# A change to a kernel

A Trainium2 kernel in raw Bass. Each change is traced through the code before it is run; then its result is given, and at the end why.

## The inputs

From the reference program:

~~~python
kernel_name = 'mk_metaformer_d2_conv_nchw128_0a6681'
~~~

The reference program's inputs, by name, type and shape:

~~~text
x: float32 [2, 128, 64, 64]
L0_conv_b1_offw: float32 [2, 128, 1, 1]
L0_conv_b1_offb: float32 [2]
L0_conv_b1_modw: float32 [1, 128, 1, 1]
L0_conv_b1_modb: float32 [1]
L0_conv_b1_regw: float32 [256, 128, 1, 1]
L0_conv_b1_gng: float32 [256]
L0_conv_b1_gnb: float32 [256]
L0_conv_b2_offw: float32 [2, 128, 1, 1]
L0_conv_b2_offb: float32 [2]
L0_conv_b2_modw: float32 [1, 128, 1, 1]
L0_conv_b2_modb: float32 [1]
L0_conv_b2_regw: float32 [256, 128, 1, 1]
L0_conv_b2_gng: float32 [256]
L0_conv_b2_gnb: float32 [256]
L0_conv_b3_offw: float32 [18, 128, 3, 3]
L0_conv_b3_offb: float32 [18]
L0_conv_b3_modw: float32 [9, 128, 3, 3]
L0_conv_b3_modb: float32 [9]
L0_conv_b3_regw: float32 [256, 128, 3, 3]
L0_conv_b3_gng: float32 [256]
L0_conv_b3_gnb: float32 [256]
L0_conv_b4_offw: float32 [98, 128, 7, 7]
L0_conv_b4_offb: float32 [98]
L0_conv_b4_modw: float32 [49, 128, 7, 7]
L0_conv_b4_modb: float32 [49]
L0_conv_b4_regw: float32 [256, 128, 7, 7]
L0_conv_b4_gng: float32 [256]
L0_conv_b4_gnb: float32 [256]
L0_conv_pool_w: float32 [256, 128, 1, 1]
L0_conv_pool_gng: float32 [256]
L0_conv_pool_gnb: float32 [256]
L0_conv_fuse_w: float32 [128, 1280, 1, 1]
L0_conv_fuse_gng: float32 [128]
L0_conv_fuse_gnb: float32 [128]
L0_ffn_router_w: float32 [128, 8]
L0_ffn_router_b: float32 [8]
L0_ffn_expert_w: float32 [8, 128, 128]
L0_ffn_expert_b: float32 [8, 128]
L1_conv_in_proj_w: float32 [512, 128]
L1_conv_dwconv_w: float32 [512, 1, 5, 5]
L1_conv_conv1d_w: float32 [256, 1, 4]
L1_conv_conv1d_b: float32 [256]
L1_conv_x_proj_w: float32 [40, 256]
L1_conv_dt_proj_w: float32 [256, 8]
L1_conv_dt_proj_b: float32 [256]
L1_conv_A_log: float32 [256, 16]
L1_conv_D: float32 [256]
L1_conv_out_proj_w: float32 [128, 256]
L1_conv_ca_fc1_w: float32 [16, 256]
L1_conv_ca_fc2_w: float32 [256, 16]
L1_conv_sa_conv_w: float32 [1, 2, 7]
L1_ffn_gate_w: float32 [64, 128]
L1_ffn_gate_b: float32 [64]
L1_ffn_weight1: float32 [64, 129, 512]
L1_ffn_weight2: float32 [64, 513, 128]
~~~

## The kernel

This version passes the check below. Parts that the changes do not touch are left out, as marked.

~~~python
from contextlib import ExitStack
import numpy as np
import concourse.bass as bass
from concourse import mybir
ALU = mybir.AluOpType
ACT = mybir.ActivationFunctionType
F32 = mybir.dt.float32
I32 = mybir.dt.int32
AX_X = mybir.AxisListType.X
P = 128
B = 2
H = W = 64
L = H * W
N = B * L
TILE = 128
TILES = N // TILE
TPG = 4
GROUPS = TILES // TPG
GPB = GROUPS // B
SPAN = TPG * TILE
O = 256
HALVES = O // P
BRANCHES = [("b4", 7), ("b3", 3), ("b1", 1), ("b2", 1)]
TAPS_OF = [k * k for _, k in BRANCHES]
TAPS = sum(TAPS_OF)
# ... lines 26 to 34 left out
    def __init__(self, eng, sem, base=0):
        self.eng, self.sem, self.base, self.n = eng, sem, base, 0
# ... lines 37 to 49 left out
    def sb(name, shape, dt=F32):
        return ctx.enter_context(nc.sbuf_tensor(f"{tag}_{name}", shape, dt))
    def pb(name, shape, dt=F32):
        return ctx.enter_context(nc.psum_tensor(f"{tag}_{name}", shape, dt))
    def sem(name):
        held.append(nc.alloc_semaphore(f"{tag}_{name}"))
        return held[-1]
# ... lines 57 to 59 left out
        _, _, sem = tools(nc, ctx, "id")
# ... lines 61 to 69 left out
def layer_norm(nc, tag, ident, x_dram, tok_sb, eps, chan_at=None):
    with ExitStack() as ctx:
        sb, pb, sem = tools(nc, ctx, tag)
# ... lines 73 to 82 left out
        loaded = [sem(f"loaded{s}") for s in range(2)]
# ... lines 84 to 96 left out
        def _(sp):
            for s in range(2):
                sp.dma_start(x_in[s][:], x_dram[0, :, s * SPAN:(s + 1) * SPAN]).then_inc(loaded[s], 16)
            for b in range(B):
                with sp.Fori(0, GPB // 2 - (1 if b == 0 else 0)) as i:
                    for s in range(2):
# ... lines 103 to 105 left out
                        sp.dma_start(x_in[s][:], x_dram[b, :, bass.ds(gl * SPAN, SPAN)]).then_inc(loaded[s], 16)
# ... lines 107 to 231 left out
def image_norm(nc, ident, d, table, t):
    x_dram, eps = d["x"], 1e-6
    with ExitStack() as ctx:
        sb, pb, sem = tools(nc, ctx, "ln0")
# ... lines 236 to 247 left out
        x_loaded = [sem(f"x_loaded{s}") for s in range(2)]
# ... lines 249 to 277 left out
        def _(pe):
            pe.sem_inc(back, 2)
            def turn(g, s):
                pe.wait_ge(x_loaded[s], (g + 2 - s) * 8)
# ... lines 282 to 341 left out
        def _(act):
            def load(b, gl, s):
                at = slice(gl * SPAN, (gl + 1) * SPAN) if isinstance(gl, int) else bass.ds(gl * SPAN, SPAN)
                nc.scalar.dma_start(x_in[s][:], x_dram[b, :, at]).then_inc(x_loaded[s], 16)
# ... lines 346 to 374 left out
def deformable(nc, ident, table, t, xp_dram, tap_w, y_dram, stats_sb, mean_sb):
# ... lines 376 to 391 left out
    with ExitStack() as ctx:
        sb, pb, sem = tools(nc, ctx, "df")
# ... lines 394 to 422 left out
        loaded = t.loaded
# ... lines 424 to 445 left out
        summed = sem("summed")
# ... lines 447 to 452 left out
        stored = [sem(f"stored{br}") for br in range(len(BRANCHES))]
# ... lines 454 to 456 left out
        def group_loop(eng, unit, after=lambda g, ring, tap: None):
# ... lines 458 to 472 left out
        def _(sp):
# ... lines 474 to 477 left out
            def load_tap(g, tap, pair):
                sp.wait_ge(multiplied, g * TAPS + tap + 3)
                at = slice(tap, tap + 1) if isinstance(tap, int) else bass.ds(tap, 1)
                sp.dma_start(tapw[pair][:].unsqueeze(1), tap_w[:, at, :]).then_inc(tap_loaded[pair], 16)
            def store(b, gl, br):
                at = slice(gl * SPAN, (gl + 1) * SPAN) if isinstance(gl, int) else bass.ds(gl * SPAN, SPAN)
                sp.wait_ge(acc_free, (b * GPB + gl) * len(BRANCHES) + br + 4)
                for h in range(HALVES):
                    sp.dma_start(y_dram[br][b, h, :, at], y_sb[br][:, h, :]).then_inc(stored[br], 16)
            def settle(b, gl, br):
                sp.wait_ge(stored[br], (b * GPB + gl + 1) * (16 * HALVES))
# ... lines 489 to 528 left out
        def _(pool):
            def unit(g, ring, use, tap, slot, pair):
                n = g * TAPS + tap
                pool.wait_ge(summed, n + 1)
# ... lines 533 to 541 left out
        def _(dve):
# ... lines 543 to 548 left out
            def unit(g, ring, use, tap, slot, pair):
# ... lines 550 to 566 left out
                dve.wait_ge(summed, n + SLOTS)
# ... lines 568 to 572 left out
                nc.vector.tensor_tensor(left, left, part_ps[:, :, 0, :], ALU.add).then_inc(paired, 1)
                nc.vector.tensor_tensor(part_ps[:, :, 1, :], corners[slot][:, :, 1, :], part_ps[:, :, 1, :],
                                        ALU.add).then_inc(paired, 1)
                dve.wait_ge(turned, n + 1)
                dve.wait_ge(paired, 2 * (n + 1))
                nc.vector.tensor_tensor(sampled[pair][:], left, part_ps[:, :, 1, :], ALU.add).then_inc(summed, 1)
# ... lines 579 to 611 left out
            def indices(c, ring):
# ... lines 613 to 625 left out
                v.tensor_tensor(index_sb[:, bass.ds(ring, 1)].rearrange("p o k j -> p (o j) k"),
                                rowi[:], first_of, ALU.add).then_inc(index_ready, 1)
# ... lines 628 to 675 left out
            for b in range(B):
                nc.vector.tensor_reduce(total[:, b:b + 1], t.xpad[:, b, HALO:HALO + H, HALO:HALO + W],
                                        mybir.AxisListType.XY, ALU.add).then_inc(reduced, 1)
            dve.wait_ge(reduced, B)
            nc.vector.tensor_scalar(mean_sb[:], total[:], 1.0 / L, None, ALU.mult).then_inc(averaged, 1)
# ... lines 681 to 691 left out
            dve.sem_inc(summed, SLOTS)
# ... lines 693 to 697 left out
        def _(pe):
# ... lines 699 to 726 left out
            def turn(g, tap, pair):
                n = g * TAPS + tap
                pe.wait_ge(operand, n + 1)
                pe.wait_ge(summed, n + SLOTS + 1)
# ... lines 731 to 751 left out
            for g in range(GROUPS):
                for tap in range(TAPS):
                    turn(g, tap, tap % 2)
                    for half, c in ((0, g + 2), (1, g + 1), (1, g + 2)):
# ... lines 756 to 758 left out
                        at = tap - TAPS if half == 1 and c == g + 2 else tap
# ... lines 760 to 768 left out
        def _(act):
# ... lines 770 to 797 left out
            def weigh(g, use, tap, slot):
                act.wait_ge(dealt, g * TAPS + tap + 1)
                act.wait_ge(gathered[slot], (use + 1) * (16 * TPG))
                for v in range(4):
                    if v == 2:
                        act.wait_ge(summed, g * TAPS + tap + SLOTS)
# ... lines 804 to 859 left out
def group_moments(nc, tag, average, mean, var, gamma, beta, scale, shift, cols, eps):
    with ExitStack() as ctx:
        sb, pb, sem = tools(nc, ctx, tag)
# ... lines 863 to 876 left out
        def _(pe):
            nc.tensor.matmul(ps[0][:, 0:cols], average[:], mean[:], start=True, stop=True).then_inc(averaged, 1)
            nc.tensor.matmul(ps[1][:, 0:cols], average[:], var[:], start=True, stop=True).then_inc(averaged, 1)
            pe.wait_ge(squared, 1)
            nc.tensor.matmul(ps[2][:, 0:cols], average[:], apart[:], start=True, stop=True).then_inc(averaged, 1)
# ... lines 882 to 886 left out
        def _(dve):
# ... lines 888 to 898 left out
            nc.vector.tensor_tensor(gvar[:], gvar[:], ps[2][:, 0:cols], ALU.add).then_inc(spread, 1)
# ... lines 900 to 909 left out
def mix_tokens(nc, d, ident, fused, scale_f, shift_f, x_dram, out_dram, norm_sb):
    E = EXPERTS
    RING = 6
    with ExitStack() as ctx:
        sb, pb, sem = tools(nc, ctx, "mx")
# ... lines 915 to 941 left out
        at = sb("at", [P, TPG, 2])
# ... lines 943 to 950 left out
        out_ps = pb("out_ps", [P, SPAN])
        expert_ps = [pb(f"expert_ps{s}", [P, E, P]) for s in range(2)]
        loaded = sem("loaded")
        cleared = sem("cleared")
        placed = sem("placed")
        x_loaded = [sem(f"x_loaded{r}") for r in range(RING)]
        active = sem("active")
# ... lines 958 to 973 left out
        gated = sem("gated")
# ... lines 975 to 980 left out
        mixed = sem("mixed")
        stored = [sem(f"stored{r}") for r in range(RING)]
        steps = sem("steps")
        block = ctx.enter_context(nc.Block())
        def cols(g):
            return slice(g * SPAN, (g + 1) * SPAN)
# ... lines 987 to 993 left out
        def _(sp):
            def load(g):
                r = g % RING
                if g >= RING:
                    sp.wait_ge(stored[r], 16 * (g // RING))
                    sp.wait_ge(turned2, g - RING + 1)
                sp.dma_start(x[r][:], pixels(x_dram, g)).then_inc(x_loaded[r], 16)
# ... lines 1001 to 1004 left out
            sp.dma_start(router_b[:], d["router_b"].broadcast_to([P, E])).then_inc(loaded, 16)
# ... lines 1006 to 1010 left out
            for g in range(GROUPS):
                sp.wait_ge(mixed, g + 1)
                sp.dma_start(pixels(out_dram, g), x[g % RING][:]).then_inc(stored[g % RING], 16)
                if g + RING - 1 < GROUPS:
                    load(g + RING - 1)
            for r in range(RING):
                sp.wait_ge(stored[r], 16 * len(range(r, GROUPS, RING)))
        @block.gpsimd
        def _(pool):
            for g in range(GROUPS):
                pool.wait_ge(x_loaded[g % RING], 16 * (g // RING + 1))
                pool.wait_ge(active, g + 1)
                nc.gpsimd.tensor_tensor(x[g % RING][:], x[g % RING][:], fused[:, cols(g)], ALU.add).then_inc(x_ready, 1)
        @block.tensor
        def _(pe):
# ... lines 1026 to 1047 left out
            def turn_mixed(g):
                pe.wait_ge(mixed, g + 1)
# ... lines 1050 to 1078 left out
            def turn_gate(g):
                pe.wait_ge(gated, g + 1)
                nc.tensor.transpose(small_ps[0:TPG * E, P:2 * P], gate[g % 2][:].rearrange("p j e -> p (j e)"),
                                    ident[:]).then_inc(gate_turned, 1)
            def add_bias(g):
                pe.wait_ge(gate_kept, g + 1)
                if g >= 1:
                    pe.wait_ge(mixed, g)
# ... lines 1087 to 1126 left out
        def _(act):
            act.wait_ge(cleared, 3)
            def activate(g):
                f = fused[:, cols(g)]
                nc.scalar.activation(f, f, ACT.Relu, bias=shift_f[:, g // GPB:g // GPB + 1],
                                     scale=scale_f[:, g // GPB:g // GPB + 1]).then_inc(active, 1)
# ... lines 1133 to 1142 left out
            def keep_norm(g):
                act.wait_ge(back2, g + 1)
                nc.scalar.activation(norm_sb[:, cols(g)], chan_ps[:], ACT.Copy).then_inc(norm_kept, 1)
# ... lines 1146 to 1173 left out
        def _(dve):
# ... lines 1175 to 1182 left out
            def weigh(g, j):
                t = g * TPG + j
                dve.wait_ge(gated, g + 1)
# ... lines 1186 to 1231 left out
            def shift(g):
                dve.wait_ge(routed, g + 1)
                own.done(v.tensor_tensor(logit[:], small_ps[:, 0:TPG * E].rearrange("p (j e) -> p j e", e=E),
                                         router_b[:].unsqueeze(1).broadcast_to([P, TPG, E]), ALU.add))
# ... lines 1236 to 1241 left out
            def rank(g):
                dve.wait_ge(exped, g + 1)
                own.done(v.tensor_reduce(total[:], ez[:], AX_X, ALU.add))
# ... lines 1245 to 1254 left out
                own.done(v.tensor_reduce(peak[:], top[:, :, 0:2], AX_X, ALU.add))
                own.settle()
                own.done(v.tensor_copy(at[:], top_at[:, :, 0:2]))
                own.done(v.reciprocal(peak[:], peak[:]))
                own.settle()
            def choose_two(g):
                mine = gate[g % 2]
                own.done(v.tensor_tensor(share[:], top[:, :, 0:2],
                                         peak[:].unsqueeze(2).broadcast_to([P, TPG, 2]), ALU.mult))
                numbers = number[:].unsqueeze(1).broadcast_to([P, TPG, E])
# ... lines 1265 to 1267 left out
                own.done(v.tensor_tensor(mine[:], numbers, every(at[:, :, 0]), ALU.is_equal))
                own.done(v.tensor_tensor(pick[:], numbers, every(at[:, :, 1]), ALU.is_equal))
# ... lines 1270 to 1273 left out
                v.tensor_tensor(mine[:], mine[:], pick[:], ALU.add).then_inc(gated, 1)
            def finish(g):
                dve.wait_ge(accumulated, TPG * (g + 1))
                v.tensor_tensor(x[g % RING][:], x[g % RING][:], out_ps[:], ALU.add).then_inc(mixed, 1)
# ... lines 1278 to 1302 left out
def fuse(nc, d, ident, y_dram, stats_sb, mean_sb, x_dram, out_dram, norm_sb):
    with ExitStack() as ctx:
        sb, pb, sem = tools(nc, ctx, "fu")
# ... lines 1306 to 1328 left out
        with ExitStack() as c2:
# ... lines 1330 to 1332 left out
            loaded = sem2("loaded")
# ... lines 1334 to 1350 left out
            def _(dve):
                own = Tally(dve, steps)
                own.done(nc.vector.memset(var[:], 0.0))
                cols = [(b, br, h) for b in range(B) for br in range(len(BRANCHES)) for h in range(HALVES)]
                for n, (b, br, h) in enumerate(cols):
                    own.done(nc.vector.bn_aggr(mvs[:, n, :], stats_sb[:, br, h, (1 + b * GPB) * 6:(1 + (b + 1) * GPB) * 6]))
                own.settle()
                for n, (b, br, h) in enumerate(cols):
# ... lines 1359 to 1369 left out
        with ExitStack() as c2:
# ... lines 1371 to 1378 left out
            active = sem2("active")
# ... lines 1380 to 1397 left out
            def _(act):
# ... lines 1399 to 1407 left out
                for b in range(B):
                    with act.Fori(0, GPB // 2) as i:
                        for s in range(2):
# ... lines 1411 to 1413 left out
                            for t in range(TERMS):
                                c = column(b, t // HALVES, t % HALVES)
                                nc.scalar.activation(y_in[s][t][:], y_in[s][t][:], ACT.Relu,
                                                     bias=shift[:, c:c + 1], scale=scale[:, c:c + 1])\
                                    .then_inc(active, 1)
# ... lines 1419 to 1422 left out
            def _(pe):
# ... lines 1424 to 1428 left out
                with pe.Fori(0, GROUPS // 2) as i:
                    for s in range(2):
                        g = 2 * i + s
                        pe.wait_ge(fused_done, g + 1)
                        for t in range(TERMS):
                            pe.wait_ge(active, g * TERMS + t + 1)
# ... lines 1435 to 1452 left out
        mix_tokens(nc, d, ident, fused, scale_f, shift_f, x_dram, out_dram, norm_sb)
class SampleTiles:
    def __init__(self, nc, ctx):
        sb, _, sem = tools(nc, ctx, "st")
# ... lines 1457 to 1463 left out
        self.loaded = sem("loaded")
# ... lines 1465 to 1475 left out
ZX = 2 * DI // P
# ... lines 1477 to 1485 left out
def project_and_filter(nc, d, ident, norm_sb, u_dram, total_sb, peak_sb, ztotal_sb, zpeak_sb):
# ... lines 1487 to 1493 left out
    RING = 8
# ... lines 1495 to 1498 left out
    with ExitStack() as ctx:
        sb, pb, sem = tools(nc, ctx, "dw")
# ... lines 1501 to 1511 left out
        loaded = sem("loaded")
# ... lines 1513 to 1521 left out
        stored = [sem(f"stored{s}") for s in range(4)]
# ... lines 1523 to 1538 left out
        def _(sp):
            sp.dma_start(in_w[:], d["in_w"]).then_inc(loaded, 16)
            sp.dma_start(dw_w[:], d["dw_w"]).then_inc(loaded, 16)
            for m in range(CHUNKS):
                blk, b, c = item(m)
                sp.wait_ge(filtered, m + 1)
                sp.dma_start(u_dram[blk, b, :, c * SPAN:(c + 1) * SPAN], u[m % 4][:]).then_inc(stored[m % 4], 16)
            for s in range(4):
                sp.wait_ge(stored[s], 16 * (CHUNKS // 4))
        @block.gpsimd
        def _(pool):
            for s in range(2):
                nc.gpsimd.memset(padded[s][:], 0.0).then_inc(cleared, 1)
            for m in range(CHUNKS):
# ... lines 1553 to 1555 left out
                for k in range(1, POOL_TAPS):
                    i = m * POOL_TAPS + k
                    pool.wait_ge(scaled_done, i + 1)
                    if k == 1:
                        nc.gpsimd.tensor_tensor(into, scaled[(i - 1) % RING][:], scaled[i % RING][:],
                                                ALU.add).then_inc(consumed, 2)
                    else:
                        pool.wait_ge(consumed, i)
                        nc.gpsimd.tensor_tensor(into, into, scaled[i % RING][:], ALU.add).then_inc(consumed, 1)
        @block.tensor
        def _(pe):
            pe.wait_ge(loaded, 32)
            pe.wait_ge(cleared, 2)
            def project(m):
# ... lines 1570 to 1572 left out
                nc.tensor.matmul(proj_ps[m % 2][:], in_w[:, blk * P:(blk + 1) * P],
                                 norm_sb[:, b * L + c * SPAN:b * L + (c + 1) * SPAN], start=True, stop=True)\
# ... lines 1575 to 1607 left out
        def _(act):
# ... lines 1609 to 1632 left out
            def add_up(m):
# ... lines 1634 to 1642 left out
                for j in range(TPG):
                    at = b * (TILES // B) + c * TPG + j
                    ins = nc.scalar.activation(junk[m % 2][:, j * P:(j + 1) * P], turn_ps[m % 2][:, j, :], ACT.Copy,
                                               accum_out=ztotal_sb[:, blk - ZX // 2, at:at + 1])
# ... lines 1647 to 1661 left out
        def _(dve):
# ... lines 1663 to 1665 left out
            def peak_z(m):
                blk, b, c = item(m)
                at = b * (TILES // B) + c * TPG
                dve.wait_ge(totalled, m + 1)
                v.tensor_reduce(zpeak_sb[:, blk - ZX // 2, at:at + TPG], turn_ps[m % 2][:], AX_X,
                                ALU.max).then_inc(peaked, 1)
            for first in range(0, CHUNKS, 2):
                both = (first, first + 1)
                for k, tap in enumerate(v_taps[:-1]):
                    for m in both:
# ... lines 1676 to 1681 left out
                        own.done(v.scalar_tensor_tensor(out=into, in0=rows_at(m, *tap), scalar=weight(m, tap),
                                                        in1=into, op0=ALU.mult, op1=ALU.add))
# ... lines 1684 to 1686 left out
                for m in both:
                    dve.wait_ge(steps, own.n - 1 if m == first else own.n - 1)
                    dve.wait_ge(consumed, (m + 1) * POOL_TAPS)
                    own.done(v.tensor_tensor(conv_ps[m % 4][:], conv_ps[m % 4][:], aside[m % 4][:], ALU.add))
                for m in both:
                    dve.wait_ge(steps, own.n - 1 if m == first else own.n)
                    dve.sem_inc(joined, 1)
                    if m >= 4:
                        dve.wait_ge(stored[m % 4], 16 * (m // 4))
                        dve.wait_ge(totalled, m - 3)
                    v.scalar_tensor_tensor(out=image(u[m % 4]), in0=rows_at(m, *v_taps[-1]),
                                           scalar=weight(m, v_taps[-1]), in1=image(conv_ps[m % 4]),
                                           op0=ALU.mult, op1=ALU.add).then_inc(filtered, 1)
# ... lines 1700 to 1708 left out
def attention(nc, d, ident, total_sb, peak_sb, ztotal_sb, zpeak_sb, conv1_sb, zs_dram, gate_dram):
    RED = DI // 16
    with ExitStack() as ctx:
        sb, pb, sem = tools(nc, ctx, "at")
# ... lines 1713 to 1728 left out
        loaded = sem("loaded")
# ... lines 1730 to 1740 left out
        summed = sem("summed")
# ... lines 1742 to 1745 left out
        def _(sp):
# ... lines 1747 to 1752 left out
            sp.dma_start(sides[:, half + L:], zeros[:]).then_inc(written, 16)
            sp.wait_ge(rows_done, 2)
            for k in range(2):
                for b in range(B):
                    t0 = b * (TILES // B)
                    sp.dma_start(zs_dram[k, b, half:half + L].rearrange("(t p) -> t p", p=P),
                                 rows[t0:t0 + TILES // B, k, :]).then_inc(written, 16)
            sp.wait_ge(written, 16 * (2 + 2 * B))
            for k in range(2):
                for b in range(B):
                    t0 = b * (TILES // B)
                    at = zs_dram[k, b]
                    src = bass.AP(tensor=at.tensor, offset=at.offset, ap=[[P, TILES // B], [1, P + SPATIAL - 1]])
                    sp.dma_start(window[t0:t0 + TILES // B, k, :], src).then_inc(windowed, 16)
            sp.wait_ge(gate_done, 1)
            sp.dma_start(gate_dram.rearrange("b (t p) -> (b t) p", p=P), gate[:]).then_inc(written, 16)
# ... lines 1769 to 1786 left out
        def _(act):
# ... lines 1788 to 1791 left out
            nc.scalar.activation(hidden[:].rearrange("p k b -> p (k b)"), ps[0][0:RED, 0:2 * B],
                                 ACT.Silu).then_inc(hidden_done, 1)
# ... lines 1794 to 1796 left out
            act.wait_ge(summed, 2 * SPATIAL)
            nc.scalar.activation(gate[:], acc[:], ACT.Sigmoid).then_inc(gate_done, 1)
        @block.vector
        def _(dve):
# ... lines 1801 to 1803 left out
            own.done(v.tensor_tensor(zmean[:], ztotal_sb[:, 0, :], ztotal_sb[:, 1, :], ALU.add))
# ... lines 1805 to 1807 left out
            for h in range(HALVES):
                own.done(v.tensor_reduce(pooled[:, h, 0, :], total_sb[:, h], AX_X, ALU.add))
                own.done(v.tensor_reduce(pooled[:, h, 1, :], peak_sb[:, h], AX_X, ALU.max))
            own.settle()
            v.tensor_scalar(pooled[:, :, 0, :], pooled[:, :, 0, :], 1.0 / L, None, ALU.mult).then_inc(pool_done, 1)
            dve.wait_ge(hidden_done, 1)
            v.tensor_tensor(both[:], hidden[:, 0, :], hidden[:, 1, :], ALU.add).then_inc(both_done, 1)
# ... lines 1815 to 1821 left out
            for n in range(2 * SPATIAL):
                k, tap = n // SPATIAL, n % SPATIAL
                src = window[:, k, tap:tap + P]
                if n == 0:
                    v.tensor_scalar(acc[:], src, spatial_w[:, 0:1], None, ALU.mult).then_inc(summed, 1)
                else:
                    dve.wait_ge(summed, n)
                    v.scalar_tensor_tensor(out=acc[:], in0=src, scalar=spatial_w[:, n:n + 1], in1=acc[:],
                                           op0=ALU.mult, op1=ALU.add).then_inc(summed, 1)
            own.settle()
def causal(nc, tag, d, b, u_dram, conv1_sb, xs_sb):
    with ExitStack() as ctx:
        sb, _, sem = tools(nc, ctx, tag)
        u = [sb(f"u{h}", [P, CONV1 - 1 + L]) for h in range(HALVES)]
        bias = sb("bias", [P, HALVES])
        loaded = [sem(f"loaded{h}") for h in range(HALVES)]
        cleared = sem("cleared")
        steps = sem("steps")
        summed = sem("summed")
        active = sem("active")
        PARTS = 4
        LP = L // PARTS
        block = ctx.enter_context(nc.Block())
        @block.sync
        def _(sp):
            for h in range(HALVES):
                sp.dma_start(u[h][:, CONV1 - 1:], u_dram[h, b]).then_inc(loaded[h], 16)
            sp.dma_start(bias[:], d["conv1_b"]).then_inc(loaded[0], 16)
        @block.vector
        def _(dve):
# ... lines 1852 to 1855 left out
            for h in range(HALVES):
                dve.wait_ge(loaded[h], 32 if h == 0 else 16)
                for k in range(CONV1):
                    for q in range(PARTS):
# ... lines 1860 to 1864 left out
                        else:
                            dve.wait_ge(steps, n - PARTS + 1)
                            ins = nc.vector.scalar_tensor_tensor(out=dst, in0=src, scalar=w, in1=dst,
                                                                 op0=ALU.mult, op1=ALU.add)
# ... lines 1869 to 1871 left out
        def _(act):
            act.wait_ge(loaded[0], 32)
            for h in range(HALVES):
                for q in range(PARTS):
                    act.wait_ge(steps, h * CONV1 * PARTS + (CONV1 - 1) * PARTS + q + 1)
                    part = xs_sb[:, h, q * LP:(q + 1) * LP]
                    nc.scalar.activation(part, part, ACT.Silu, bias=bias[:, h:h + 1]).then_inc(active, 1)
def step_sizes(nc, tag, d, b, ident, xs_sb, delta_sb, dut_sb, bt_sb, c_dram):
# ... lines 1880 to 1882 left out
    with ExitStack() as ctx:
        sb, pb, sem = tools(nc, ctx, tag)
# ... lines 1885 to 1899 left out
        loaded = sem("loaded")
# ... lines 1901 to 1903 left out
        stored = [sem(f"stored{s}") for s in range(2)]
# ... lines 1905 to 1915 left out
        def cols(c):
            return slice(c * SPAN, (c + 1) * SPAN)
        @block.sync
        def _(sp):
# ... lines 1920 to 1922 left out
            for c in range(GPB):
                sp.wait_ge(kept, c + 1)
                sp.dma_start(c_dram[b, :, cols(c)], low[c % 2][STATES:BC, :]).then_inc(stored[c % 2], 16)
            for s in range(2):
                sp.wait_ge(stored[s], 16 * (GPB // 2))
        @block.tensor
        def _(pe):
            pe.wait_ge(loaded, 16 * 3)
            def project(c):
                if c >= 1:
                    pe.wait_ge(kept, c)
                for h in range(HALVES):
                    m = nc.tensor.matmul(low_ps[0:BC + DT_RANK, :], xproj[:, h, :], xs_sb[:, h, cols(c)],
# ... lines 1936 to 1944 left out
            def turn(c):
# ... lines 1946 to 1949 left out
                for q in range(2):
                    if c >= 1:
                        pe.wait_ge(turn_kept, 2 * (c - 1) + q + 1)
                    for j in range(2):
                        at = (2 * q + j) * TILE
                        for h in range(HALVES):
                            t = nc.tensor.transpose(dut_ps[q][:, j, h * P:(h + 1) * P], du[c % 2][:, h, at:at + TILE],
# ... lines 1957 to 1968 left out
        def _(act):
            act.wait_ge(loaded, 16 * 3)
            act.wait_ge(one_set, 1)
            def keep_low(c):
                act.wait_ge(lowered, c + 1)
                if c >= 2:
                    act.wait_ge(spread, HALVES * (c - 1))
                    act.wait_ge(turned, 2 * (c - 1))
                    act.wait_ge(stored[c % 2], 16 * (c // 2))
# ... lines 1978 to 1994 left out
            def keep_turned(c):
                for q in range(2):
                    act.wait_ge(turned, 2 * c + q + 1)
                    at = c * TPG + 2 * q
                    nc.scalar.activation(dut_sb[:, at:at + 2, :], dut_ps[q][:], ACT.Copy).then_inc(turn_kept, 1)
# ... lines 2000 to 2012 left out
        def _(dve):
# ... lines 2014 to 2017 left out
            for c in range(GPB):
                s = c % 2
                for h in both:
                    dve.wait_ge(exped, HALVES * c + h + 1)
                    own.done(v.tensor_scalar(poly[h][:], e_sb[s][h][:], SERIES[0], SERIES[1], ALU.mult, ALU.add))
                for term in (0.0, *SERIES[2:]):
                    for h in both:
                        dve.wait_ge(steps, own.n - 1)
                        own.done(v.scalar_tensor_tensor(out=poly[h][:], in0=poly[h][:], scalar=term,
                                                        in1=e_sb[s][h][:], op0=ALU.add, op1=ALU.mult))
# ... lines 2028 to 2034 left out
                for h in both:
                    dve.wait_ge(steps, own.n - 1 + h)
                    v.scalar_tensor_tensor(out=delta_sb[:, h, cols(c)], in0=v_sb[s][h][:], scalar=0.0,
                                           in1=poly[h][:], op0=ALU.max, op1=ALU.add).then_inc(stepped, 1)
                if c >= 2:
                    dve.wait_ge(turned, 2 * (c - 1))
                for h in both:
                    dve.wait_ge(stepped, HALVES * c + h + 1)
                    v.tensor_tensor(du[s][:, h, :], delta_sb[:, h, cols(c)], xs_sb[:, h, cols(c)],
# ... lines 2044 to 2048 left out
def scan(nc, tag, d, b, ident, delta_sb, dut_sb, bt_sb, c_dram):
    CHUNKS = L // CHUNK
    LANES = STATES * HALVES
    RING = 4
    with ExitStack() as ctx:
        sb, pb, sem = tools(nc, ctx, tag)
# ... lines 2055 to 2065 left out
        loaded = sem("loaded")
# ... lines 2067 to 2087 left out
        def _(sp):
            sp.dma_start(a_log[:], d["a_log"]).then_inc(loaded, 16)
            def fetch(ch, n, s):
# ... lines 2091 to 2093 left out
                sp.dma_start(c_row[s][:], row.broadcast_to([P, CHUNK])).then_inc(c_loaded[s], 16)
# ... lines 2095 to 2130 left out
        def _(dve):
# ... lines 2132 to 2143 left out
            def advance(ch, n, s):
                k = ch * STATES + n
                for h in range(HALVES):
# ... lines 2147 to 2151 left out
                    v.tensor_tensor_scan(out=state[2 * s + h][:], data0=decay[2 * s + h][:], data1=drive_ps[h][:],
                                         initial=carry[:, bass.ds(n, 1), h], op0=ALU.mult,
                                         op1=ALU.add).then_inc(scanned, 1)
# ... lines 2155 to 2176 left out
                for j in range(TPC):
                    t = nc.tensor.transpose(drive_ps[h][:, j * TILE:(j + 1) * TILE],
                                            product[s][:, j, h * P:(h + 1) * P], ident[:])
                t.then_inc(turned, 1)
            def gather(ch, n, s, h):
                u = (ch * STATES + n) * HALVES + h
                first = isinstance(n, int) and n == 0
                last = isinstance(n, int) and n == STATES - 1
                pe.wait_ge(read_done, u + 1 + RING)
                if first and ch > 0:
                    pe.wait_ge(y_kept, (ch - 1) * HALVES + h + 1)
                for j in sorted(range(TPC), key=lambda j: last and j % 4 == 0):
                    opens, closes = first and j % 4 == 0, last and j % 4 == 0
                    m = nc.tensor.matmul(y_ps[h][:, j, :], read[2 * s + h][:, j * TILE:(j + 1) * TILE], ident[:],
                                         start=opens, stop=closes, is_transpose=True,
                                         skip_group_check=not (opens or closes))
                m.then_inc(added, 1)
            def step(ch, n, s):
                k = ch * STATES + n
                ends = isinstance(n, int) and n == STATES - 1 and ch == CHUNKS - 1
                if not ends:
                    turn(k + 1, 1 - s, 0)
                if not isinstance(n, int) or n > 0:
                    gather(ch, n - 1, 1 - s, 1)
                elif ch > 0:
                    gather(ch - 1, STATES - 1, 1, 1)
                if not ends:
                    turn(k + 1, 1 - s, 1)
                gather(ch, n, s, 0)
            for h in range(HALVES):
                turn(0, 0, h)
            for ch in range(CHUNKS):
                states(pe, ch, step)
            gather(CHUNKS - 1, STATES - 1, 1, 1)
def gate_and_project(nc, tag, d, b, ident, xs_sb, yt_sb, u_dram, gate_dram, x_dram, out_dram):
    with ExitStack() as ctx:
# ... lines 2213 to 2227 stand in the diff
        skipped = sem("skipped")
# ... lines 2229 to 2270 stand in the diff
                dve.wait_ge(turned, c + 1)
                if c >= 2:
                    dve.wait_ge(product, c - 1)
                for h in range(HALVES):
                    v.scalar_tensor_tensor(out=gated[s][:, h, :], in0=xs_sb[:, h, cols(c)], scalar=skip[:, h:h + 1],
# ... lines 2276 to 2286 stand in the diff
                if c + 1 < GPB:
                    weigh(c + 1)
                mix(c)
                if c >= 1:
                    finish(c - 1)
            finish(GPB - 1)
# ... lines 2293 to 2301 stand in the diff
            def turn(c):
                if c >= 2:
                    pe.wait_ge(skipped, HALVES * (c - 1))
                for h in range(HALVES):
                    for j in range(TPG):
                        t = nc.tensor.transpose(y_ps[c % 2][:, h, j * TILE:(j + 1) * TILE],
                                                yt_sb[:, c * TPG + j, h * P:(h + 1) * P], ident[:])
                t.then_inc(turned, 1)
            def project(c):
                s = c % 2
                pe.wait_ge(mixed, c + 1)
                if c >= 2:
                    pe.wait_ge(summed, c - 1)
                for h in range(HALVES):
                    m = nc.tensor.matmul(out_ps[s][:], out_w[:, h, :], gated[s][:, h, :],
                                         start=(h == 0), stop=(h == HALVES - 1))
                m.then_inc(product, 1)
            turn(0)
            turn(1)
            for c in range(GPB):
                project(c)
                if c + 2 < GPB:
                    turn(c + 2)
def convolutions(nc, d, ident, x2, x3):
    def scratch(name, shape):
        return nc.dram_tensor(name, shape, F32, kind="Internal").ap()
    y_dram = [scratch(f"y_{n}", [B, HALVES, P, L]) for n, _ in BRANCHES]
    u_dram = scratch("u", [ZX, B, P, L])
    zs_dram = scratch("zs", [2, B, L + SPATIAL - 1])
    gate_dram = scratch("gate", [B, L])
    c_dram = scratch("c", [B, STATES, L])
    with ExitStack() as ctx:
        sb, _, _ = tools(nc, ctx, "l1")
        conv1_sb = sb("conv1", [P, HALVES, B, CONV1])
        stats_sb = sb("stats", [P, len(BRANCHES), HALVES, (GROUPS + 1) * 6])
        mean_sb = sb("mean", [P, B])
        layer0_conv(nc, d, ident, y_dram, stats_sb, mean_sb)
        with ExitStack() as c1:
# ... lines 2340 to 2347 left out
            project_and_filter(nc, d, ident, norm_sb, u_dram, total_sb, peak_sb, ztotal_sb, zpeak_sb)
            attention(nc, d, ident, total_sb, peak_sb, ztotal_sb, zpeak_sb, conv1_sb, zs_dram, gate_dram)
        for b in range(B):
            sweep(nc)
            with ExitStack() as c1:
                sb1, _, _ = tools(nc, c1, f"l1i{b}")
                xs_sb = sb1("xs", [P, HALVES, L])
                causal(nc, f"ca{b}", d, b, u_dram, conv1_sb, xs_sb)
                dut_sb = sb1("dut", [P, TILES // B, DI])
                with ExitStack() as c2:
                    sb2, _, _ = tools(nc, c2, f"l1s{b}")
                    delta_sb = sb2("delta", [P, HALVES, L])
# ... lines 2360 to 2362 left out
                gate_and_project(nc, f"gp{b}", d, b, ident, xs_sb, dut_sb, u_dram, gate_dram, x2, x3)
    sweep(nc)
SPECIALISTS = 64
HIDDEN = 512
HCH = HIDDEN // P
EPG = 4
EGROUPS = SPECIALISTS // EPG
WSLOTS = 4
# ... lines 2371 to 2373 left out
def choose(nc, d, ident, norm_sb, tok_sb, chosen, pooled_sb, w1, w2, w_loaded):
    with ExitStack() as ctx:
        sb, pb, sem = tools(nc, ctx, "ch")
        gate_w = sb("gate_w", [P, B, P])
        gate_b = sb("gate_b", [P, 1])
        prob = sb("prob", [P, L])
        taken = sb("taken", [P, L])
# ... lines 2381 to 2388 left out
        loaded = sem("loaded")
# ... lines 2390 to 2405 left out
        def _(sp):
            sp.wait_ge(cleared, 1)
            for b in range(B):
                rows = slice(b * SPECIALISTS, (b + 1) * SPECIALISTS)
                sp.dma_start(gate_w[:, b, rows], d["gate_w"]).then_inc(loaded, 16)
                sp.dma_start(gate_b[rows, :], d["gate_b"]).then_inc(loaded, 16)
            for s in range(WSLOTS):
                expert_weights(sp, d, w1, w2, w_loaded, s, s)
        @block.tensor
        def _(pe):
            pe.wait_ge(loaded, 16 * 2 * B)
            with pe.Fori(0, GPB // 2) as i:
                for s in range(2):
                    c = 2 * i + s
                    pe.wait_ge(kept, c + 1)
                    for b in range(B):
                        m = nc.tensor.matmul(logit_ps[s][:], gate_w[:, b, :],
                                             norm_sb[:, bass.ds(b * L + c * SPAN, SPAN)],
# ... lines 2424 to 2482 left out
def specialists(nc, d, ident, pooled_sb, back_sb, w1, w2, w_loaded):
    ROWS = B * EPG
    with ExitStack() as ctx:
        sb, pb, sem = tools(nc, ctx, "sx")
# ... lines 2487 to 2494 left out
        out_ps = [pb(f"out_ps{s}", [P, EPG * P]) for s in range(2)]
# ... lines 2496 to 2501 left out
        active = sem("active")
# ... lines 2503 to 2508 left out
        def _(sp):
# ... lines 2510 to 2513 left out
            with sp.Fori(0, TURNS - 1) as i:
                for s in range(WSLOTS):
                    g = (i + 1) * WSLOTS + s
                    sp.wait_ge(second_done, g - WSLOTS + 1)
                    expert_weights(sp, d, w1, w2, w_loaded, g, s)
        @block.gpsimd
        def _(pool):
            pool.wait_ge(cleared, B + 1)
            for g in range(EGROUPS):
                pool.wait_ge(out_done, g + 3)
                for b in range(B):
                    at = b * SPECIALISTS + g * EPG
                    nc.gpsimd.dma_start(back_sb[b][at:at + EPG, :], out_sb[g % 2][b:b + 1, :]
# ... lines 2527 to 2530 left out
        def _(pe):
            def first(g, s, use):
                pe.wait_ge(w_loaded[s], (use + 1) * 32)
# ... lines 2534 to 2538 left out
            def turn(g, s):
                pe.wait_ge(pre_done, g + 3)
                pe.wait_ge(active, g + 1)
# ... lines 2542 to 2545 left out
            def second(g, s):
                pe.wait_ge(active, g + 3)
                pe.wait_ge(out_done, g + 1)
                for e in range(EPG):
                    for j in range(HCH):
                        m = nc.tensor.matmul(out_ps[s % 2][0:B, e * P:(e + 1) * P], hid[s % 2][:, j, e::EPG],
# ... lines 2552 to 2563 left out
        def _(dve):
# ... lines 2565 to 2575 left out
            def bias_first(g, s):
# ... lines 2577 to 2579 left out
                v.tensor_tensor(pre[s][:], hid_ps[s][0:ROWS, :], bias1[:, g, :], ALU.add).then_inc(pre_done, 1)
            def bias_second(g, s):
# ... lines 2582 to 2584 left out
                v.tensor_tensor(out_sb[s][:], out_ps[s][0:B, :], bias2[:, g * EPG * P:(g + 1) * EPG * P],
                                ALU.add).then_inc(out_done, 1)
# ... lines 2587 to 2592 left out
        def _(act):
            act.sem_inc(active, 2)
            for g in range(EGROUPS):
# ... lines 2596 to 2599 left out
                nc.scalar.activation(hid[s][:].rearrange("p j r -> p (j r)"), turn_ps[s][:, 0:HCH * ROWS],
                                     ACT.Gelu).then_inc(active, 1)
def give_back(nc, chosen, back_sb, x_dram, out_dram):
    with ExitStack() as ctx:
        sb, pb, sem = tools(nc, ctx, "gb")
        x = [sb(f"x{s}", [P, 2 * SPAN]) for s in range(4)]
        ps = [pb(f"ps{s}", [P, 2, SPAN]) for s in range(4)]
        loaded = [sem(f"loaded{s}") for s in range(4)]
        product = sem("product")
        summed = sem("summed")
        stored = sem("stored")
        block = ctx.enter_context(nc.Block())
        PARTS = L // (2 * SPAN)
        @block.sync
        def _(sp):
            for b in range(B):
                for q in range(PARTS):
                    n = b * PARTS + q
                    at = slice(q * 2 * SPAN, (q + 1) * 2 * SPAN)
                    if n >= 4:
                        m = n - 4
                        sp.wait_ge(summed, m + 1)
                        mb, mq = m // PARTS, m % PARTS
                        sp.dma_start(out_dram[mb, :, mq * 2 * SPAN:(mq + 1) * 2 * SPAN], x[m % 4][:])\
                            .then_inc(stored, 16)
                        sp.wait_ge(stored, 16 * (m + 1))
                    sp.dma_start(x[n % 4][:], x_dram[b, :, at]).then_inc(loaded[n % 4], 16)
            for m in range(B * PARTS - 4, B * PARTS):
                sp.wait_ge(summed, m + 1)
                mb, mq = m // PARTS, m % PARTS
                sp.dma_start(out_dram[mb, :, mq * 2 * SPAN:(mq + 1) * 2 * SPAN], x[m % 4][:]).then_inc(stored, 16)
            sp.wait_ge(stored, 16 * B * PARTS)
        @block.tensor
        def _(pe):
            for b in range(B):
                for q in range(PARTS):
                    n = b * PARTS + q
                    if n >= 4:
                        pe.wait_ge(summed, n - 3)
                    for k in range(2):
                        at = (2 * q + k) * SPAN
                        m = nc.tensor.matmul(ps[n % 4][:, k, :], back_sb[b][:], chosen[:, at:at + SPAN],
# ... lines 2642 to 2644 left out
        def _(dve):
            for n in range(B * PARTS):
                dve.wait_ge(loaded[n % 4], 16 * (n // 4 + 1))
                dve.wait_ge(product, n + 1)
                nc.vector.tensor_tensor(x[n % 4][:], x[n % 4][:], ps[n % 4][:].rearrange("p k n -> p (k n)"),
                                        ALU.add).then_inc(summed, 1)
def layer1_ffn(nc, d, ident, x3, out):
    with ExitStack() as ctx:
        sb, _, sem = tools(nc, ctx, "l1f")
        chosen = sb("chosen", [P, L])
# ... lines 2655 to 2658 left out
        w_loaded = [sem(f"w_loaded{s}") for s in range(WSLOTS)]
        with ExitStack() as c1:
# ... lines 2661 to 2665 left out
            choose(nc, d, ident, norm_sb, tok_sb, chosen, pooled_sb, w1, w2, w_loaded)
        specialists(nc, d, ident, pooled_sb, back_sb, w1, w2, w_loaded)
        give_back(nc, chosen, back_sb, x3, out)
def build(nc, d, out):
    x2, x3 = [nc.dram_tensor(f"x{n}", [B, P, L], F32, kind="Internal").ap() for n in (2, 3)]
    RETIRED.clear()
    with ExitStack() as ctx:
        sb, _, _ = tools(nc, ctx, "main")
# ... lines 2674 to 2684 left out
def shape_constants():
    token = np.arange(TILE)
    base = np.zeros((P, 2, TAPS), np.float32)
    at = 0
    for _, k in BRANCHES:
        for tap in range(k * k):
            base[:, 0, at] = token // W + tap // k - k // 2
            base[:, 1, at] = token % W + tap % k - k // 2
            at += 1
    rows = np.tile((2.0 * (np.arange(TILES) % (TILES // B))).astype(np.float32), (P, 1))
    return base, rows
def laid_out(i):
    i = {k: np.asarray(v) for k, v in i.items()}
    d = {"x": i["x"].reshape(B, P, L)}
    c = "L0_conv_"
    for name, key in (("b4", "ow4"), ("b3", "ow3"), ("b1", "ow1"), ("b2", "ow2")):
        cols = conv_columns(i[f"{c}{name}_offw"], i[f"{c}{name}_modw"])
        d[key] = cols if cols.shape[1] > 1 else cols[:, 0, 0]
# ... lines 2703 to 2715 left out
    at = np.arange(P)
    for name, size in (("average16", O // 16), ("average8", P // 16)):
        d[name] = ((at[:, None] // size == at[None] // size) / size).astype(np.float32)
# ... lines 2719 to 2739 left out
    d["skip"] = halves(i[m + "D"])
    d["out_w"] = halves(i[m + "out_proj_w"].T)
# ... lines 2742 to 2764 left out
~~~

## The check

Each version is built for the chip and then run in the instruction-level simulator with its race detector on. The run must end, and the outputs must be finite and agree with the reference within bounds. A version can fail by a data race, a semaphore race, a deadlock, NaN or inf, wrong values, a read of memory that it has not written, or a refusal by the build. The simulator fills memory that was never written with NaN and refuses most reads of bytes that still belong to an earlier tile.

## Change 1, to the kernel above

~~~diff
--- before.py
+++ after.py
@@ -2213,15 +2213,16 @@
         sb, pb, sem = tools(nc, ctx, tag)
         out_w = sb("out_w", [P, HALVES, P])
         skip = sb("skip", [P, HALVES])
-        att = [sb(f"att{s}", [P, SPAN]) for s in range(2)]
-        z = [sb(f"z{s}", [P, HALVES, SPAN]) for s in range(2)]
+        att = sb("att", [P, L])
+        z = sb("z", [P, HALVES, L])
         gated = [sb(f"gated{s}", [P, HALVES, SPAN]) for s in range(2)]
-        x = [sb(f"x{s}", [P, SPAN]) for s in range(3)]
+        x = sb("x", [P, L])
         y_ps = [pb(f"y_ps{s}", [P, HALVES, SPAN]) for s in range(2)]
         out_ps = [pb(f"out_ps{s}", [P, SPAN]) for s in range(2)]
         w_loaded = sem("w_loaded")
-        loaded = [sem(f"loaded{s}") for s in range(2)]
-        x_loaded = [sem(f"x_loaded{s}") for s in range(3)]
+        att_loaded = [sem(f"att_loaded{s}") for s in range(2)]
+        z_loaded = [sem(f"z_loaded{c}") for c in range(GPB)]
+        x_loaded = [sem(f"x_loaded{q}") for q in range(GPB // 2)]
         weighed = sem("weighed")
         active = sem("active")
         turned = sem("turned")
@@ -2229,42 +2230,41 @@
         mixed = sem("mixed")
         product = sem("product")
         summed = sem("summed")
-        stored = [sem(f"stored{s}") for s in range(3)]
+        stored = sem("stored")
         block = ctx.enter_context(nc.Block())
         def cols(c):
             return slice(c * SPAN, (c + 1) * SPAN)
         @block.sync
         def _(sp):
-            def load(c):
-                s = c % 2
-                if c >= 2:
-                    sp.wait_ge(mixed, c - 1)
-                sp.dma_start(att[s][:], gate_dram[b:b + 1, cols(c)].broadcast_to([P, SPAN])).then_inc(loaded[s], 16)
-                for h in range(HALVES):
-                    sp.dma_start(z[s][:, h, :], u_dram[HALVES + h, b, :, cols(c)]).then_inc(loaded[s], 16)
-                if c >= 3:
-                    sp.wait_ge(stored[c % 3], 16 * (c // 3))
-                sp.dma_start(x[c % 3][:], x_dram[b, :, cols(c)]).then_inc(x_loaded[c % 3], 16)
-            def store(c):
+            def load_z(c):
+                sp.dma_start(z[:, :, cols(c)], u_dram[HALVES:2 * HALVES, b, :, cols(c)].rearrange("h p n -> p h n"))\
+                    .then_inc(z_loaded[c], 16)
+            def load_x(q):
+                at = slice(2 * q * SPAN, 2 * (q + 1) * SPAN)
+                sp.dma_start(x[:, at], x_dram[b, :, at]).then_inc(x_loaded[q], 16)
+            load_z(0)
+            sp.dma_start(att[:, 0:SPAN], gate_dram[b:b + 1, 0:SPAN].broadcast_to([P, SPAN])).then_inc(att_loaded[0], 16)
+            sp.dma_start(skip[:], d["skip"]).then_inc(w_loaded, 16)
+            sp.dma_start(out_w[:], d["out_w"]).then_inc(w_loaded, 16)
+            load_z(1)
+            sp.dma_start(att[:, SPAN:], gate_dram[b:b + 1, SPAN:].broadcast_to([P, L - SPAN])).then_inc(att_loaded[1], 16)
+            load_x(0)
+            for c in range(2, GPB):
+                load_z(c)
+                if c % 2 == 1:
+                    load_x(c // 2)
+            for c in range(GPB):
                 sp.wait_ge(summed, c + 1)
-                sp.dma_start(out_dram[b, :, cols(c)], x[c % 3][:]).then_inc(stored[c % 3], 16)
-            load(0)
-            sp.dma_start(out_w[:], d["out_w"]).then_inc(w_loaded, 16)
-            sp.dma_start(skip[:], d["skip"]).then_inc(w_loaded, 16)
-            load(1)
-            for c in range(GPB):
-                if c + 2 < GPB:
-                    load(c + 2)
-                store(c)
-            for s in range(3):
-                sp.wait_ge(stored[s], 16 * len(range(s, GPB, 3)))
+                sp.dma_start(out_dram[b, :, cols(c)], x[:, cols(c)]).then_inc(stored, 16)
+            sp.wait_ge(stored, 16 * GPB)
         @block.vector
         def _(dve):
             v = nc.vector
             def weigh(c):
-                s = c % 2
-                dve.wait_ge(loaded[s], (c // 2 + 1) * 16 * (1 + HALVES))
-                v.tensor_tensor(z[s][:], z[s][:], att[s][:].unsqueeze(1).broadcast_to([P, HALVES, SPAN]),
+                dve.wait_ge(att_loaded[min(c, 1)], 16)
+                dve.wait_ge(z_loaded[c], 16)
+                v.tensor_tensor(z[:, :, cols(c)], z[:, :, cols(c)],
+                                att[:, cols(c)].unsqueeze(1).broadcast_to([P, HALVES, SPAN]),
                                 ALU.mult).then_inc(weighed, 1)
             def mix(c):
                 s = c % 2
@@ -2276,11 +2276,11 @@
                                            in1=y_ps[s][:, h, :], op0=ALU.mult, op1=ALU.add).then_inc(skipped, 1)
                 dve.wait_ge(active, c + 1)
                 dve.wait_ge(skipped, HALVES * (c + 1))
-                v.tensor_tensor(gated[s][:], z[s][:], gated[s][:], ALU.mult).then_inc(mixed, 1)
+                v.tensor_tensor(gated[s][:], z[:, :, cols(c)], gated[s][:], ALU.mult).then_inc(mixed, 1)
             def finish(c):
                 dve.wait_ge(product, c + 1)
-                dve.wait_ge(x_loaded[c % 3], 16 * (c // 3 + 1))
-                v.tensor_tensor(x[c % 3][:], x[c % 3][:], out_ps[c % 2][:], ALU.add).then_inc(summed, 1)
+                dve.wait_ge(x_loaded[c // 2], 16)
+                v.tensor_tensor(x[:, cols(c)], x[:, cols(c)], out_ps[c % 2][:], ALU.add).then_inc(summed, 1)
             weigh(0)
             dve.wait_ge(w_loaded, 32)
             for c in range(GPB):
@@ -2293,9 +2293,8 @@
         @block.scalar
         def _(act):
             for c in range(GPB):
-                s = c % 2
                 act.wait_ge(weighed, c + 1)
-                nc.scalar.activation(z[s][:], z[s][:], ACT.Silu).then_inc(active, 1)
+                nc.scalar.activation(z[:, :, cols(c)], z[:, :, cols(c)], ACT.Silu).then_inc(active, 1)
         @block.tensor
         def _(pe):
             pe.wait_ge(w_loaded, 32)
~~~

### Trace

1. The diff, hunk by hunk.
- Allocations: `att` goes from 2 x [P, SPAN] to [P, L]; `z` from 2 x [P, HALVES, SPAN] to [P, HALVES, L]; `x` from 3 x [P, SPAN] to [P, L]. `loaded[2]` becomes `att_loaded[2]` and `z_loaded[8]`. `x_loaded` goes from 3 to 4, and `stored` from 3 to 1.
- Sync block: ring loads with waits on `mixed` and `stored` become upfront loads without waits. The two per-half z DMAs become one rearranged DMA. Stores all increment `stored`.
- Vector block: `weigh`, `mix` and `finish` use `cols(c)` slices and the new semaphores.
- Scalar block: Silu on `z[:, :, cols(c)]`.
- `gated`, `y_ps`, `out_ps` and the PE block are untouched.

2. Constants. L = 4096, N = 8192, TILES = 64, GROUPS = 16, GPB = 8, SPAN = 512, HALVES = 2. DI is 256, since `ZX = 2 * DI // P` must cover u_dram blocks 0 to 3 (two for the convolution, two for z). The q index of `x_loaded` runs 0 to 3, each covering 1024 columns.

3. Space per partition. New: att 16 KiB, z 32 KiB, x 16 KiB, gated 8 KiB, out_w 1 KiB, about 73 KiB; the old total was about 27 KiB. Live around it: `xs_sb` 2*4096*4 = 32 KiB, `dut_sb` 32*256*4 = 32 KiB, and `stats_sb` 4*2*17*6*4 = 3264 bytes. That gives about 141 KiB plus the tensors of `build`, whose lines are left out. The Trainium skill (SBUF) gives about 208 KiB usable, so about 67 KiB remains for them. `delta_sb` and its companions belong to c2, which closes before this function if the call's indentation is as printed, and it is. The exact total cannot be formed, but the headroom is wide. PSUM is unchanged: y_ps takes 2 banks each and out_ps one each, six banks in all.

4. Semaphores. New count: 1 + 2 + 8 + 4 + 7 (weighed, active, turned, skipped, mixed, product, summed) + 1 = 23, against 16 before. Could the supply be exceeded? `sweep(nc)` runs at the start of each b, and its body is left out. The span holding causal, step_sizes, scan and this function adds only 7. The stretch before the first printed sweep holds the fuse and mix_tokens sets, which together are larger, so the peak is likely not here.

5. The z load. Destination `z[:, :, cols(c)]` is [128, 2, 512]: dim 0 steps partitions and the later dims stay inside the row, at h*4096 + c*512. Source `u_dram[2:4, b, :, cols(c)]` is [2, 128, 512], rearranged to [128, 2, 512]. Is a non-leading partition step hidden here? No: the rearrangement is on the DRAM side. The last dim is contiguous, in 2 KiB runs; 256 runs over 16 engines is far below 65,535. Blocks 2 and 3 equal the old `HALVES + h`. The single DMA adds 16, and `dve.wait_ge(z_loaded[c], 16)` matches; the old count of 48 included att and two halves.

6. The att load. `att[:, 0:SPAN]` comes from gate_dram columns 0..511 and signals att_loaded[0]; `att[:, SPAN:]` has 3584 columns and signals att_loaded[1]. For c = 0, `min(c, 1)` = 0. For c = 1 the slice 512..1023 is under att_loaded[1]; c = 7 reads 3584..4095, also under it. Each semaphore has one DMA and one threshold of 16, so no partial count of another DMA can satisfy a wait.

7. The x load. load_x(0) writes 0..1023. In the loop c = 3, 5, 7 give q = 1, 2, 3, writing up to 4095. finish(0) and finish(1) wait on x_loaded[0]; finish(4) on x_loaded[2]; finish(7) on x_loaded[3]. All are issued and covered.

8. The removed waits. The old `sp.wait_ge(mixed, c - 1)` protected z[s] and att[s] from being overwritten while in use, and the `stored` wait protected x. Does anything now write a used column twice by DMA? Each column of att, z and x is loaded exactly once, so there is no such reuse. Could the early loads hit bytes still used by the previous stage? The loads start inside this function's own Block, after scan's Block; a DMA of scan still in flight would matter, but scan only loads a_log, for which ScalarE waits, and c_row chunks, for which GpSimd waits. The old load(0) and load(1) also began at once; the larger buffers reach more of the old addresses. scan's a_log and c_row loads feed its computation, so they have landed by its end. No unwaited write is visible.

9. In-place chain on z. For c = 3: weigh(3) waits z_loaded[3] and att_loaded[1], writes z[:, :, 1536:2048] and increments weighed to 4. ACT waits weighed >= 4, runs Silu over the same columns and sets active to 4. mix(3) waits active >= 4 before reading. In the DVE program weigh(c + 1) precedes mix(c), so weigh(4) touches 2048..2559 while ACT works on 1536..2047: disjoint. First trip: weigh(0), `w_loaded` 32, weigh(1), mix(0). Last trip: mix(7), finish(6), then finish(7). Both w_loaded DMAs still total 32, so their swapped order is harmless.

10. gated, y_ps and out_ps. mix(c) for c >= 2 still waits product >= c - 1, so chunk c - 2's matmul has finished with gated[s]. project(c) waits mixed >= c + 1 and summed >= c - 1. turn(c) waits skipped >= 2(c - 1). None of these depended on SP's removed waits. Deadlock question: SP issues every load with no wait, then waits summed 1 to 8, which finish supplies. No cycle forms.

11. The stores. Store c waits `summed >= c + 1`, then reads x[:, cols(c)]. Meanwhile finish(c + 1) writes the next columns: disjoint. Does sharing `stored` among eight in-flight DMAs create a partial-count hazard? The Trainium skill (DMA) warns that an intermediate value can mix DMAs. The only wait is `16 * GPB` = 128, the full sum, reachable only when all eight have landed. This protects both x's memory and the next stage's reading of out_dram.

12. Operand legality. `tensor_tensor` takes z[P, 2, 512] with outer step 4096 and att broadcast to [P, 2, 512], both in SBUF from partition 0. Silu takes the same strided shape in and out, 1024 elements, under ScalarE's limit. finish has x in SBUF and out_ps in PSUM, so only one PSUM input.

13. Weighing. No fault was found. The riskiest new access is the DVE reading `z[:, :, cols(c)]` and the long att slice straight after unthrottled loads; `dve.wait_ge(att_loaded[min(c, 1)], 16)` and `dve.wait_ge(z_loaded[c], 16)` close it. What remains open is the unprinted space and semaphore totals, both with apparent room. The forecast is a pass.

Verdict before the run: it passes the check (chance of passing: 90 in 100).

### Result

The version passed the check. It also gave the right result on a Trainium2 chip.

## Why change 1 passed

A near version failed with a semaphore race:

~~~text
SemaphoreRace: DVE (I-54709) waits for semaphore $138 gp0_att_loaded >= 16, which can be met by SP (I-54674) (incremented it to 16) and also by SP (I-54678) (incremented it to 32): on hardware the wait may pass after either.
~~~

From that version to this one:

~~~diff
--- before.py
+++ after.py
@@ -2221,5 +2221,5 @@
         out_ps = [pb(f"out_ps{s}", [P, SPAN]) for s in range(2)]
         w_loaded = sem("w_loaded")
-        att_loaded = sem("att_loaded")
+        att_loaded = [sem(f"att_loaded{s}") for s in range(2)]
         z_loaded = [sem(f"z_loaded{c}") for c in range(GPB)]
         x_loaded = [sem(f"x_loaded{q}") for q in range(GPB // 2)]
@@ -2244,9 +2244,9 @@
                 sp.dma_start(x[:, at], x_dram[b, :, at]).then_inc(x_loaded[q], 16)
             load_z(0)
-            sp.dma_start(att[:, 0:SPAN], gate_dram[b:b + 1, 0:SPAN].broadcast_to([P, SPAN])).then_inc(att_loaded, 16)
+            sp.dma_start(att[:, 0:SPAN], gate_dram[b:b + 1, 0:SPAN].broadcast_to([P, SPAN])).then_inc(att_loaded[0], 16)
             sp.dma_start(skip[:], d["skip"]).then_inc(w_loaded, 16)
             sp.dma_start(out_w[:], d["out_w"]).then_inc(w_loaded, 16)
             load_z(1)
-            sp.dma_start(att[:, SPAN:], gate_dram[b:b + 1, SPAN:].broadcast_to([P, L - SPAN])).then_inc(att_loaded, 16)
+            sp.dma_start(att[:, SPAN:], gate_dram[b:b + 1, SPAN:].broadcast_to([P, L - SPAN])).then_inc(att_loaded[1], 16)
             load_x(0)
             for c in range(2, GPB):
@@ -2262,5 +2262,5 @@
             v = nc.vector
             def weigh(c):
-                dve.wait_ge(att_loaded, 16 if c == 0 else 32)
+                dve.wait_ge(att_loaded[min(c, 1)], 16)
                 dve.wait_ge(z_loaded[c], 16)
                 v.tensor_tensor(z[:, :, cols(c)], z[:, :, cols(c)],
~~~

The easiest place to break was the att load, now two DMAs: 512 columns for `weigh(0)`, then 3584 for the rest. The SP queue issues both with no wait in between, so both can be in flight.

The near version put both on one `att_loaded` and waited `16 if c == 0 else 32`. Its message says the wait for 16 can be met by I-54674 (to 16) and also by I-54678 (to 32). By position these are likely the `att[:, 0:SPAN]` and `att[:, SPAN:]` loads, and I-54709 likely the wait in `weigh(0)`.

The rule comes from the message, and the Trainium skill's DMA page agrees: engines finish independently, so with two DMAs in flight on one semaphore a partial count can come from the later one.

The passing version gives each load its own semaphore, and `dve.wait_ge(att_loaded[min(c, 1)], 16)` picks it. `z_loaded[c]` and `x_loaded[c // 2]` also have one DMA each. `w_loaded` and `stored` are shared, but their only waits, 32 and `16 * GPB` = 128, are the full sums.

The removed ring waits are not missed, because every column of `att`, `z` and `x` is loaded once.

The trace in hindsight. The forecast was right. Step 6 decided it: one DMA and one threshold of 16 per att semaphore, "so no partial count of another DMA can satisfy a wait". That is exactly what the near version lacked. Step 11 applied the same rule to `stored`. Recounted: 23 semaphores against 16, 73 KiB against 27 KiB, six PSUM banks, and sums of 32, 48 and 128 all hold.

Steps 3 and 4 rested on left-out lines for the tensors of `build` and the body of `sweep`. Step 8 partly guessed that scan leaves no DMA in flight. The passing run settles space, semaphore supply and that overlap for the simulator; the correct chip run supports them there.

To carry over. When ring loads become upfront loads issued without waits, check each load semaphore: a wait below its full sum needs a semaphore of its own for that DMA, unless every increment the wait does not count is ordered after the wait or after the increments it counts, while a shared one whose increments are not so ordered is sound only if its wait is for the full sum.
